# A change to a kernel

A Trainium2 kernel in raw Bass. Each change is traced through the code before it is run; then its result is given, and at the end why.

## The inputs

From the reference program:

~~~python
kernel_name = 'mk_recurrent_d1_jaxref_r8_56b3d5'
~~~

The reference program's inputs, by name, type and shape:

~~~text
L0_attn_inputs: float32 [16, 512, 128]
L0_attn_W_rkv: float32 [128, 384]
L0_attn_b_rkv: float32 [384]
L0_attn_W_o: float32 [128, 128]
L0_attn_b_o: float32 [128]
L0_attn_nu_log: float32 [128]
L0_attn_gamma_log: float32 [128]
L0_ffn_weight: float32 [128, 128]
L0_ffn_bias: float32 [128]
~~~

## The kernel

This version passes the check below. Parts that the changes do not touch are left out, as marked.

~~~python
import concourse.bass as bass
from concourse import mybir
from contextlib import ExitStack
def build(nc, x_in, w_rkv, b_rkv, w_o, b_o, nu_log, gamma_log, w_ffn, b_ffn, out):
    f32, fp8 = mybir.dt.float32, mybir.dt.float8e4
    ALU, ACT, AX = mybir.AluOpType, mybir.ActivationFunctionType, mybir.AxisListType
    SEQS, L, D = x_in.shape
    P = 128
    TPP = L // P
    W = TPP * D
    GS = 4
    NG = SEQS // GS
    TILES = GS * TPP
    QB = 32
    BPS = W // QB
    BPW = D // QB
    FP6_MAX = 7.5
    EPS_LN, EPS_SCALE, EPS_DEN = 1e-5, 1e-30, 1e-6
    FP8_SHIFT = 64.0
    DEN_SCALE = 2.0 ** -32
    LN_EXP_SET, SILU_TANH_SET = 6, 18
    x_v = x_in.rearrange("s (p j) f -> p s (j f)", j=TPP)
    out_v = out.rearrange("s (p j) f -> p s (j f)", j=TPP)
    ctx = ExitStack()
    with ctx:
# ... lines 26 to 34 left out
        stats = sb("stats", [P, TILES, 6])
        mean2 = sb("mean2", [P, TILES])
        negmean = sb("negmean", [P, TILES])
        mdiff = sb("mdiff", [P, TILES])
        m2 = sb("m2", [P, TILES])
        var = sb("var", [P, TILES])
        rstd = sb("rstd", [P, TILES])
        shift = sb("shift", [P, TILES])
        xn = sb("xn", [P, GS, W])
        absmax = sb("absmax", [P, GS * BPS])
        scale = sb("scale", [P, GS * BPS])
        iscale = sb("iscale", [P, GS * BPS])
        q = sb("q", [P, GS, W], fp8)
        xd = sb("xd", [P, GS, W])
        k = sb("k", [P, GS, W])
        kv = sb("kv", [P, GS, W])
        num = sb("num", [P, GS, W])
        den = sb("den", [P, GS, W])
        mixed = sb("mixed", [P, GS, W])
        recept = sb("recept", [P, GS, W])
        gate = sb("gate", [P, GS, W])
        wrkv_sb = sb("wrkv_sb", [P, 3 * D])
        wo_sb = sb("wo_sb", [P, D])
        wos_sb = sb("wos_sb", [P, D])
        wf_sb = sb("wf_sb", [P, D])
        wq = sb("wq", [P, D], fp8)
        wd = sb("wd", [P, D])
        wdT = sb("wdT", [P, D])
        wmax = sb("wmax", [P, BPW])
        wscale = sb("wscale", [P, BPW])
        wiscale = sb("wiscale", [P, BPW])
        ident = sb("ident", [P, P])
        cols = sb("cols", [P, 7])
        b_r, b_k, b_v, b_oc, b_f, nu, gl = (cols[:, c:c + 1] for c in range(7))
        half_br = sb("half_br", [P, 1])
        nu_gl = sb("nu_gl", [P, 1])
        exp_nu = sb("exp_nu", [P, 1])
        lam = sb("lam", [P, 1])
        gam1 = sb("gam1", [P, 1])
        gam = sb("gam", [P, 1])
        eps_ln_den = sb("eps_ln_den", [P, 1])
        minus_half = sb("minus_half", [P, TILES])
        turned_ps = [ps("turned_ps0"), ps("turned_ps1")]
        k_ps, v_ps = ps("k_ps"), ps("v_ps")
        r_ps, z_ps, s_ps, o_ps = ps("r_ps"), ps("z_ps"), ps("s_ps"), ps("o_ps")
        w_loaded = sem("w_loaded")
        cols_loaded = sem("cols_loaded")
        ident_zero = sem("ident_zero")
        ident_ready = sem("ident_ready")
        consts_ready = sem("consts_ready")
        nu_gl_ready = sem("nu_gl_ready")
        exps_ready = sem("exps_ready")
        wd_ready = sem("wd_ready")
        wdT_done = sem("wdT_done")
        wdT_ready = sem("wdT_ready")
        wos_ready = sem("wos_ready")
        wchain = sem("wchain")
        act_chain = sem("act_chain")
        x_first = [sem(f"x_first{s}") for s in range(GS)]
        x_loaded = sem("x_loaded")
        stored = sem("stored")
        stats_done = sem("stats_done")
        moments = sem("moments")
        var_ready = sem("var_ready")
        rstd_ready = sem("rstd_ready")
        shift_ready = sem("shift_ready")
        xn_ready = sem("xn_ready")
        absmax_ready = sem("absmax_ready")
        scale_ready = sem("scale_ready")
        iscale_ready = sem("iscale_ready")
        q_ready = sem("q_ready")
        xd_ready = sem("xd_ready")
        turned = sem("turned")
        turned_ready = sem("turned_ready")
        k_done = sem("k_done")
        v_done = sem("v_done")
        r_done = sem("r_done")
        z_done = sem("z_done")
        s_done = sem("s_done")
        o_done = sem("o_done")
        k_ready = sem("k_ready")
        kv_ready = sem("kv_ready")
        y2_ready = sem("y2_ready")
        y1_ready = sem("y1_ready")
        den_ready = sem("den_ready")
        num_ready = sem("num_ready")
        ln_ready = sem("ln_ready")
        inv_ready = sem("inv_ready")
        ratio_ready = sem("ratio_ready")
        recept_ready = sem("recept_ready")
        gate_ready = sem("gate_ready")
        mixed_ready = sem("mixed_ready")
# ... lines 127 to 138 stand in the diff
            n = ap.shape[1]
            return ap.rearrange("p (b i) -> p b i", i=1).to_broadcast([P, n, QB])
        @block.sync
# ... lines 142 to 147 stand in the diff
                sp.wait_ge(x_loaded, g * 16)
            with sp.Fori(0, NG) as g:
                for s in range(GS):
                    sp.wait_ge(result_ready, g * GS + (s + 1))
                    sp.dma_start(out_v[:, bass.ds(g * GS + s, 1), :].rearrange("p s n -> p (s n)"),
                                 x_all[:, seq(g, s)]).then_inc(stored, 16)
            sp.wait_ge(stored, SEQS * 16)
        @block.gpsimd
        def _(pool):
            nc.gpsimd.memset(ident[:, :], 0.0).then_inc(ident_zero, 1)
            nc.gpsimd.memset(minus_half[:, :], -0.5).then_inc(ident_zero, 1)
# ... lines 159 to 172 stand in the diff
            def ratio(g, s, first=False):
                n = g * GS + (s + 1)
                pool.wait_ge(inv_ready, n)
                pool.wait_ge(num_ready, n)
                if not first:
# ... lines 178 to 193 stand in the diff
            step(NG - 1, last=True)
# ... lines 195 to 202 stand in the diff
                    elif j == 0:
# ... lines 204 to 223 stand in the diff
                nc.vector.tensor_reduce(absmax[:, s * BPS:(s + 1) * BPS], blocks(xn[:, s, :]), AX.X, ALU.max,
                                        apply_absolute_value=True).then_inc(absmax_ready, 1)
            def block_scales(g):
                dve.wait_ge(absmax_ready, (g + 1) * GS)
                nc.vector.tensor_scalar(scale[:, :], absmax[:, :], FP8_SHIFT / FP6_MAX, FP8_SHIFT * EPS_SCALE,
                                        ALU.mult, ALU.max).then_inc(scale_ready, 1)
            def inverse_scales(g):
                dve.wait_ge(scale_ready, g + 1)
                nc.vector.reciprocal(iscale[:, :], scale[:, :]).then_inc(iscale_ready, 1)
            def quantise(g):
                dve.wait_ge(x_first[0], 16)
                dve.wait_ge(iscale_ready, g + 1)
# ... lines 236 to 242 stand in the diff
                dve.wait_ge(v_done, n)
                if not first:
                    dve.wait_ge(ratio_ready, n - GS)
                nc.vector.scalar_tensor_tensor(kv[:, s, :], v_ps[:, :], b_v, k[:, s, :], ALU.add, ALU.mult)\
                    .then_inc(kv_ready, 1)
                nc.vector.tensor_tensor_scan(den[:, s, :], lam[:, 0:1].to_broadcast([P, W]), k[:, s, :], 0.0,
                                             ALU.mult, ALU.add).then_inc(y2_ready, 1)
                dve.wait_ge(kv_ready, n)
                nc.vector.tensor_tensor_scan(num[:, s, :], lam[:, 0:1].to_broadcast([P, W]), kv[:, s, :], 0.0,
                                             ALU.mult, ALU.add).then_inc(y1_ready, 1)
                dve.wait_ge(y2_ready, n)
                nc.vector.scalar_tensor_tensor(den[:, s, :], k[:, s, :], gam[:, 0:1], den[:, s, :],
                                               ALU.mult, ALU.add).then_inc(den_ready, 1)
# ... lines 256 to 317 stand in the diff
            nc.vector.tensor_scalar(wos_sb[:, :], wo_sb[:, :], 0.5 * DEN_SCALE, None, ALU.mult)\
                .then_inc(wos_ready, 1)
            nc.vector.tensor_reduce(wmax[:, :], blocks(wf_sb[:, :]), AX.X, ALU.max, apply_absolute_value=True)\
                .then_inc(wchain, 1)
            dve.wait_ge(wchain, 1)
            nc.vector.tensor_scalar(wscale[:, :], wmax[:, :], FP8_SHIFT / FP6_MAX, FP8_SHIFT * EPS_SCALE,
                                    ALU.mult, ALU.max).then_inc(wchain, 1)
            dve.wait_ge(wchain, 2)
            nc.vector.reciprocal(wiscale[:, :], wscale[:, :]).then_inc(wchain, 1)
            dve.wait_ge(wchain, 3)
            nc.vector.tensor_tensor(blocks(wq[:, :]), blocks(wf_sb[:, :]), spread(wiscale[:, :]), ALU.mult, saturate=False)\
                .then_inc(wchain, 1)
# ... lines 330 to 367 stand in the diff
            act.wait_ge(act_chain, 1)
# ... lines 369 to 375 stand in the diff
                                               x_all[:, bass.ds(g * (GS * W) + t * D, D)], ACT.Identity,
                                               bias=shift[:, t:t + 1], scale=rstd[:, t:t + 1])
                ins.then_inc(xn_ready, 1)
            def copy_xnT(g, s):
                act.wait_ge(turned, xn_turn(g, s))
                nc.scalar.activation(xnT_all[:, seq(g, s)], turned_ps[s % 2][:, :], ACT.Copy).then_inc(turned_ready, 1)
            def copy_xdT(g, s):
                act.wait_ge(turned, xd_turn(g, s))
                nc.scalar.activation(xdT_all[:, seq(g, s)], turned_ps[s % 2][:, :], ACT.Copy).then_inc(turned_ready, 1)
            def keys(g, s):
                act.wait_ge(k_done, g * GS + (s + 1))
                nc.scalar.activation(k[:, s, :], k_ps[:, :], ACT.Exp, bias=b_k).then_inc(k_ready, 1)
            def reciprocal(g, s):
                n = g * GS + (s + 1)
                act.wait_ge(den_ready, n)
                nc.scalar.activation(den[:, s, :], den[:, s, :], ACT.Ln, bias=eps_ln_den[:, 0:1], scale=DEN_SCALE)\
# ... lines 392 to 408 stand in the diff
                if not first:
                    reciprocal(g - 1, 3)
# ... lines 411 to 458 stand in the diff
                                              ident[:, :])
                ins.then_inc(turned, 1)
            def transpose_xn(g, s):
# ... lines 462 to 510 stand in the diff
                    gates_in(g - 1, 2)
                    project(g - 1, 0)
# ... lines 513 to 520 stand in the diff
                transpose_xd(g, 1)
                values(g, 2)
                transpose_xd(g, 2)
                transpose_xd(g, 3)
                if not first:
                    untranspose(g - 1, 1)
                keys(g, 3)
# ... lines 528 to 572 stand in the diff
def kernel(**inputs):
    import numpy as _np
    import concourse.bacc as _bacc
    from concourse import mybir as _mybir
    from concourse.bass_utils import run_bass_kernel_spmd as _run
    nc = _bacc.Bacc("TRN2", target_bir_lowering=False, num_devices=1)
    arrays, args = {}, []
    for name in _INS:
        a = _np.ascontiguousarray(inputs[name])
        arrays[f"in_{name}_dram"] = a
        args.append(nc.dram_tensor(f"in_{name}_dram", a.shape, _mybir.dt.from_np(a.dtype), kind="ExternalInput").ap())
    for i, (shape, dtype) in enumerate(_OUTS):
        dt = _mybir.dt.from_np(_np.dtype(dtype))
        args.append(nc.dram_tensor(f"out_{i}_dram", shape, dt, kind="ExternalOutput").ap())
    build(nc, *args)
    r = _run(nc, [arrays], core_ids=[0])
    got = tuple(r.results[0][f"out_{i}_dram"] for i in range(len(_OUTS)))
    return got[0]
~~~

## The check

Each version is built for the chip and then run in the instruction-level simulator with its race detector on. The run must end, and the outputs must be finite and agree with the reference within bounds. A version can fail by a data race, a semaphore race, a deadlock, NaN or inf, wrong values, a read of memory that it has not written, or a refusal by the build. The simulator fills memory that was never written with NaN and refuses most reads of bytes that still belong to an earlier tile. The race detector takes semaphore waits and drains, with what follows from them, as order. Queue order serves between TensorE's matmuls and transposes, except in the row-tile case below; on another engine it does not order a compute instruction's write after an earlier compute instruction's read, whatever the distance. It also counts as data races, when nothing orders them, two engines on one PSUM bank and 32-partition quadrant, reads included; two matmuls from different row tiles of one tiling mode into one bank and quadrant; and two Pool instructions in which different Q7 cores both read or both write the same 16 partitions, the cores being counted from each operand's start partition. A wait on an engine's compute instruction covers its earlier compute instructions. Most reads of SBUF or PSUM bytes last written under another tensor's name are refused, padding included.

## Change 1, to the kernel above

~~~diff
--- before.py
+++ after.py
@@ -127,12 +127,20 @@
         gated_ready = sem("gated_ready")
         result_ready = sem("result_ready")
         block = ctx.enter_context(nc.Block())
+        def calls_before(g):
+            return g + (GS - 1)
         def seq(g, s):
             return bass.ds(g * (GS * W) + s * W, W)
         def xn_turn(g, s):
             return g * (2 * GS) + (s + 1)
         def xd_turn(g, s):
             return g * (2 * GS) + (GS + s + 1)
+        def positive(count):
+            return type(count) is not int or count > 0
+        late_recept, late_gate = xn, xd
+        late_z = [z_ps, r_ps, k_ps, v_ps]
+        late_s = [s_ps, turned_ps[0], s_ps, turned_ps[0]]
+        late_o = [o_ps, turned_ps[1], o_ps, turned_ps[1]]
         def blocks(ap):
             return ap.rearrange("p (b i) -> p b i", i=QB)
         def spread(ap):
@@ -142,6 +150,9 @@
         def _(sp):
             for s in range(GS):
                 sp.dma_start(x_all[:, s * W:(s + 1) * W], x_v[:, s, :]).then_inc(x_first[s], 16)
+            sp.dma_start(wrkv_sb[:, :], w_rkv).then_inc(w_loaded, 16)
+            sp.dma_start(wf_sb[:, :], w_ffn).then_inc(w_loaded, 16)
+            sp.dma_start(wo_sb[:, :], w_o).then_inc(w_loaded, 16)
             for g in range(1, NG):
                 sp.dma_start(x_all[:, g * GS * W:(g + 1) * GS * W].rearrange("p (s n) -> p s n", s=GS),
                              x_v[:, g * GS:(g + 1) * GS, :]).then_inc(x_loaded, 16)
@@ -159,14 +170,23 @@
             pool.wait_ge(ident_zero, 2)
             nc.gpsimd.affine_select(out=ident[:, :], in_=ident[:, :], compare_op=ALU.not_equal, fill=1.0, base=0,
                                     pattern=[[-1, P]], channel_multiplier=1).then_inc(ident_ready, 1)
-            def inv_std(g):
-                pool.wait_ge(var_ready, g + 1)
-                nc.gpsimd.tensor_tensor(rstd[:, :], var[:, :], minus_half[:, :], ALU.pow).then_inc(rstd_ready, 1)
-                pool.wait_ge(rstd_ready, g + 1)
-                nc.gpsimd.tensor_tensor(shift[:, :], negmean[:, :], rstd[:, :], ALU.mult).then_inc(shift_ready, 1)
+            def inv_std(lo, hi, calls):
+                pool.wait_ge(var_ready, calls + 1)
+                nc.gpsimd.tensor_tensor(rstd[:, lo:hi], var[:, lo:hi], minus_half[:, lo:hi], ALU.pow)\
+                    .then_inc(rstd_ready, 1)
+                pool.wait_ge(rstd_ready, calls + 1)
+                nc.gpsimd.tensor_tensor(shift[:, lo:hi], negmean[:, lo:hi], rstd[:, lo:hi], ALU.mult)\
+                    .then_inc(shift_ready, 1)
             def dequantise(g):
+                if type(g) is int and g == 0:
+                    for s in range(GS):
+                        pool.wait_ge(q_ready, s + 1)
+                        nc.gpsimd.tensor_tensor(blocks(xd[:, s, :]), blocks(q[:, s, :]),
+                                                spread(scale[:, s * BPS:(s + 1) * BPS]), ALU.mult)\
+                            .then_inc(xd_ready, 1)
+                    return
                 pool.wait_ge(ident_ready, 1)
-                pool.wait_ge(q_ready, g + 1)
+                pool.wait_ge(q_ready, calls_before(g) + 1)
                 nc.gpsimd.tensor_tensor(blocks(xd[:, :, :].rearrange("p s n -> p (s n)")),
                                         blocks(q[:, :, :].rearrange("p s n -> p (s n)")),
                                         spread(scale[:, :]), ALU.mult).then_inc(xd_ready, 1)
@@ -178,16 +198,20 @@
                     pool.wait_ge(s_done, n - GS)
                 nc.gpsimd.tensor_tensor(mixed[:, s, :], num[:, s, :], den[:, s, :], ALU.mult).then_inc(ratio_ready, 1)
             def step(g, first=False, last=False):
-                if not last:
-                    inv_std(g + 1)
+                if not (first or last):
+                    inv_std(0, TILES, calls_before(g + 1))
+                if first:
+                    dequantise(0)
                 if not first:
                     ratio(g - 1, GS - 1, first=type(g) is int and g == 1)
                 for s in range(GS - 1):
                     ratio(g, s, first)
                 if not last:
                     dequantise(g + 1)
-            inv_std(0)
-            dequantise(0)
+            for s in range(GS):
+                inv_std(s * TPP, (s + 1) * TPP, s)
+            pool.wait_ge(xn_ready, GS)
+            inv_std(0, TILES, calls_before(1))
             step(0, first=True)
             with pool.Fori(1, NG - 1) as g:
                 step(g)
@@ -195,8 +219,8 @@
             ratio(NG - 1, GS - 1)
         @block.vector
         def _(dve):
-            def statistics(g):
-                for j in range(TILES):
+            def statistics(g, lo, hi, calls):
+                for j in range(lo, hi):
                     if type(g) is int and g == 0:
                         if j % TPP == 0:
                             dve.wait_ge(x_first[j // TPP], 16)
@@ -204,20 +228,21 @@
                         dve.wait_ge(x_loaded, g * 16)
                     ins = nc.vector.bn_stats(stats[:, j, :], x_all[:, bass.ds(g * (GS * W) + j * D, D)])
                 ins.then_inc(stats_done, 1)
-                dve.wait_ge(stats_done, g + 1)
-                nc.vector.tensor_tensor(mdiff[:, :], stats[:, :, 1], stats[:, :, 4], ALU.subtract)\
-                    .then_inc(moments, 1)
-                nc.vector.tensor_tensor(m2[:, :], stats[:, :, 2], stats[:, :, 5], ALU.add).then_inc(moments, 1)
-                nc.vector.tensor_tensor(mean2[:, :], stats[:, :, 1], stats[:, :, 4], ALU.add).then_inc(moments, 1)
-                dve.wait_ge(moments, g * 5 + 1)
-                nc.vector.scalar_tensor_tensor(mdiff[:, :], mdiff[:, :], D / 4.0, mdiff[:, :], ALU.mult, ALU.mult)\
-                    .then_inc(moments, 1)
-                dve.wait_ge(moments, g * 5 + 3)
-                nc.vector.tensor_scalar(negmean[:, :], mean2[:, :], -0.5, None, ALU.mult)
-                dve.wait_ge(moments, g * 5 + 4)
-                nc.vector.tensor_tensor(m2[:, :], m2[:, :], mdiff[:, :], ALU.add).then_inc(moments, 1)
-                dve.wait_ge(moments, g * 5 + 5)
-                nc.vector.tensor_scalar(var[:, :], m2[:, :], 1.0 / D, EPS_LN, ALU.mult, ALU.add)\
+                dve.wait_ge(stats_done, calls + 1)
+                even_mean, odd_mean = stats[:, lo:hi, 1], stats[:, lo:hi, 4]
+                even_m2, odd_m2 = stats[:, lo:hi, 2], stats[:, lo:hi, 5]
+                nc.vector.tensor_tensor(mdiff[:, lo:hi], even_mean, odd_mean, ALU.subtract).then_inc(moments, 1)
+                nc.vector.tensor_tensor(m2[:, lo:hi], even_m2, odd_m2, ALU.add).then_inc(moments, 1)
+                nc.vector.tensor_tensor(mean2[:, lo:hi], even_mean, odd_mean, ALU.add).then_inc(moments, 1)
+                dve.wait_ge(moments, calls * 5 + 1)
+                nc.vector.scalar_tensor_tensor(mdiff[:, lo:hi], mdiff[:, lo:hi], D / 4.0, mdiff[:, lo:hi],
+                                               ALU.mult, ALU.mult).then_inc(moments, 1)
+                dve.wait_ge(moments, calls * 5 + 3)
+                nc.vector.tensor_scalar(negmean[:, lo:hi], mean2[:, lo:hi], -0.5, None, ALU.mult)
+                dve.wait_ge(moments, calls * 5 + 4)
+                nc.vector.tensor_tensor(m2[:, lo:hi], m2[:, lo:hi], mdiff[:, lo:hi], ALU.add).then_inc(moments, 1)
+                dve.wait_ge(moments, calls * 5 + 5)
+                nc.vector.tensor_scalar(var[:, lo:hi], m2[:, lo:hi], 1.0 / D, EPS_LN, ALU.mult, ALU.add)\
                     .then_inc(var_ready, 1)
             def block_maxima(g, s):
                 dve.wait_ge(xn_ready, g * GS + (s + 1))
@@ -236,7 +261,8 @@
                 for s in range(GS):
                     ins = nc.vector.tensor_tensor(blocks(q[:, s, :]), blocks(xn[:, s, :]),
                                                   spread(iscale[:, s * BPS:(s + 1) * BPS]), ALU.mult, saturate=False)
-                ins.then_inc(q_ready, 1)
+                    if s == GS - 1 or type(g) is int and g == 0:
+                        ins.then_inc(q_ready, 1)
             def mix(g, s, first=False):
                 n = g * GS + (s + 1)
                 dve.wait_ge(k_ready, n)
@@ -256,62 +282,101 @@
                 dve.wait_ge(y1_ready, n)
                 nc.vector.scalar_tensor_tensor(num[:, s, :], kv[:, s, :], gam[:, 0:1], num[:, s, :],
                                                ALU.mult, ALU.add).then_inc(num_ready, 1)
-            def receive(g, s):
+            def receive(g, s, recept=recept):
                 n = g * GS + (s + 1)
                 dve.wait_ge(recept_ready, n)
                 dve.wait_ge(ratio_ready, n)
                 nc.vector.scalar_tensor_tensor(mixed[:, s, :], recept[:, s, :], 1.0, mixed[:, s, :], ALU.add, ALU.mult)\
                     .then_inc(mixed_ready, 1)
-            def gating(g, s):
+            def gating(g, s, s_ps=s_ps, gate=gate):
                 n = g * GS + (s + 1)
                 dve.wait_ge(gate_ready, n)
                 dve.wait_ge(s_done, n)
                 nc.vector.scalar_tensor_tensor(gate[:, s, :], s_ps[:, :], b_oc, gate[:, s, :], ALU.add, ALU.mult)\
                     .then_inc(gated_ready, 1)
-            def residual(g, s):
+            def residual(g, s, o_ps=o_ps):
                 dve.wait_ge(o_done, g * GS + (s + 1))
                 nc.vector.tensor_tensor(x_all[:, seq(g, s)], o_ps[:, :], x_all[:, seq(g, s)], ALU.add)\
                     .then_inc(result_ready, 1)
-            def step(g, first=False, last=False):
-                if not last:
-                    statistics(g + 1)
-                if not first:
-                    receive(g - 1, 0)
-                mix(g, 0, first)
-                if not first:
-                    gating(g - 1, 0)
-                    receive(g - 1, 1)
-                mix(g, 1, first)
-                if not first:
-                    residual(g - 1, 0)
-                    gating(g - 1, 1)
-                    receive(g - 1, 2)
-                mix(g, 2, first)
-                if not first:
-                    residual(g - 1, 1)
-                    gating(g - 1, 2)
-                    receive(g - 1, 3)
-                if not last:
-                    block_maxima(g + 1, 0)
-                    block_maxima(g + 1, 1)
-                mix(g, 3, first)
-                if not first:
-                    residual(g - 1, 2)
-                    gating(g - 1, 3)
-                if not last:
-                    block_maxima(g + 1, 2)
-                    block_maxima(g + 1, 3)
-                    block_scales(g + 1)
-                if not first:
-                    residual(g - 1, 3)
-                if not last:
-                    inverse_scales(g + 1)
-                    quantise(g + 1)
-            statistics(0)
+            def first_step():
+                mix(0, 0, first=True)
+                for s in range(GS):
+                    block_maxima(0, s)
+                block_scales(0)
+                inverse_scales(0)
+                quantise(0)
+                mix(0, 1, first=True)
+                mix(0, 2, first=True)
+                block_maxima(1, 0)
+                block_maxima(1, 1)
+                mix(0, 3, first=True)
+                block_maxima(1, 2)
+                block_maxima(1, 3)
+                block_scales(1)
+                inverse_scales(1)
+                quantise(1)
+            def step(g):
+                statistics(g + 1, 0, TILES, calls_before(g + 1))
+                receive(g - 1, 0)
+                mix(g, 0)
+                gating(g - 1, 0)
+                receive(g - 1, 1)
+                mix(g, 1)
+                residual(g - 1, 0)
+                gating(g - 1, 1)
+                receive(g - 1, 2)
+                mix(g, 2)
+                residual(g - 1, 1)
+                gating(g - 1, 2)
+                receive(g - 1, 3)
+                block_maxima(g + 1, 0)
+                block_maxima(g + 1, 1)
+                mix(g, 3)
+                residual(g - 1, 2)
+                gating(g - 1, 3)
+                block_maxima(g + 1, 2)
+                block_maxima(g + 1, 3)
+                block_scales(g + 1)
+                inverse_scales(g + 1)
+                quantise(g + 1)
+                residual(g - 1, 3)
+            def last_step(g):
+                mix(g, 0)
+                receive(g - 1, 0)
+                mix(g, 1)
+                gating(g - 1, 0)
+                receive(g - 1, 1)
+                mix(g, 2)
+                residual(g - 1, 0)
+                gating(g - 1, 1)
+                receive(g - 1, 2)
+                mix(g, 3)
+                residual(g - 1, 1)
+                gating(g - 1, 2)
+                receive(g - 1, 3)
+                receive(g, 0, late_recept)
+                residual(g - 1, 2)
+                gating(g - 1, 3)
+                receive(g, 1, late_recept)
+                receive(g, 2, late_recept)
+                residual(g - 1, 3)
+                gating(g, 0, late_s[0], late_gate)
+                receive(g, 3, late_recept)
+                gating(g, 1, late_s[1], late_gate)
+                residual(g, 0, late_o[0])
+                gating(g, 2, late_s[2], late_gate)
+                residual(g, 1, late_o[1])
+                gating(g, 3, late_s[3], late_gate)
+                residual(g, 2, late_o[2])
+                residual(g, 3, late_o[3])
+            for s in range(GS):
+                statistics(0, s * TPP, (s + 1) * TPP, s)
             nc.vector.memset(eps_ln_den[:, :], EPS_DEN * DEN_SCALE).then_inc(consts_ready, 1)
-            dve.wait_ge(cols_loaded, 7 * 16)
+            dve.wait_ge(cols_loaded, 5 * 16)
             nc.vector.tensor_tensor(nu_gl[:, :], nu, gl, ALU.add).then_inc(nu_gl_ready, 1)
             nc.vector.tensor_scalar(half_br[:, :], b_r, 0.5, None, ALU.mult).then_inc(consts_ready, 1)
+            dve.wait_ge(shift_ready, GS)
+            statistics(1, 0, TILES, calls_before(1))
             dve.wait_ge(exps_ready, 1)
             nc.vector.tensor_scalar(gam[:, :], gam1[:, :], -1.0, None, ALU.add).then_inc(consts_ready, 1)
             dve.wait_ge(w_loaded, 3 * 16)
@@ -330,38 +395,23 @@
             dve.wait_ge(wchain, 4)
             nc.vector.tensor_tensor(blocks(wd[:, :]), blocks(wq[:, :]), spread(wscale[:, :]), ALU.mult)\
                 .then_inc(wd_ready, 1)
-            for s in range(GS):
-                block_maxima(0, s)
-            block_scales(0)
-            inverse_scales(0)
-            quantise(0)
             dve.wait_ge(exps_ready, 2)
             dve.wait_ge(consts_ready, 3)
-            step(0, first=True)
+            first_step()
             with dve.Fori(1, NG - 1) as g:
                 step(g)
-            step(NG - 1, last=True)
-            for i in range(GS + 2):
-                if i < GS:
-                    receive(NG - 1, i)
-                if 0 <= i - 1 < GS:
-                    gating(NG - 1, i - 1)
-                if 0 <= i - 2 < GS:
-                    residual(NG - 1, i - 2)
+            last_step(NG - 1)
         @block.scalar
         def _(act):
             def load_set(n):
                 act.add_instruction(mybir.InstLoadActFuncSet(
                     name=nc.get_next_instruction_name(), engine=mybir.EngineType.Activation, act_func_set_id=n,
                     ins=[], outs=[]))
-            for i, (dst, src) in enumerate((
-                    (b_r, b_rkv[0:D]), (b_k, b_rkv[D:2 * D]), (b_v, b_rkv[2 * D:3 * D]), (b_oc, b_o), (b_f, b_ffn),
-                    (nu, nu_log), (gl, gamma_log))):
+            load_set(LN_EXP_SET)
+            for dst, src in ((nu, nu_log), (gl, gamma_log), (b_oc, b_o), (b_f, b_ffn)):
                 act.dma_start(dst, src.rearrange("(p a) -> p a", a=1)).then_inc(cols_loaded, 16)
-            act.dma_start(wrkv_sb[:, :], w_rkv).then_inc(w_loaded, 16)
-            act.dma_start(wo_sb[:, :], w_o).then_inc(w_loaded, 16)
-            act.dma_start(wf_sb[:, :], w_ffn).then_inc(w_loaded, 16)
-            load_set(LN_EXP_SET)
+            with nc.allow_non_contiguous_dma(reason="three columns of 128"):
+                act.dma_start(cols[:, 0:3], b_rkv.rearrange("(c p) -> p c", p=P)).then_inc(cols_loaded, 16)
             act.wait_ge(nu_gl_ready, 1)
             nc.scalar.activation(gam1[:, :], nu_gl[:, :], ACT.Exp).then_inc(exps_ready, 1)
             nc.scalar.activation(exp_nu[:, :], nu, ACT.Exp).then_inc(act_chain, 1)
@@ -369,7 +419,7 @@
             nc.scalar.activation(lam[:, :], exp_nu[:, :], ACT.Exp, scale=-1.0).then_inc(exps_ready, 1)
             act.wait_ge(consts_ready, 2)
             def normalise(g, s):
-                act.wait_ge(shift_ready, g + 1)
+                act.wait_ge(shift_ready, s + 1 if type(g) is int and g == 0 else calls_before(g) + 1)
                 for j in range(TPP):
                     t = s * TPP + j
                     ins = nc.scalar.activation(xn[:, s, j * D:(j + 1) * D],
@@ -392,17 +442,18 @@
                     .then_inc(ln_ready, 1)
                 act.wait_ge(ln_ready, n)
                 nc.scalar.activation(den[:, s, :], den[:, s, :], ACT.Exp, scale=-1.0).then_inc(inv_ready, 1)
-            def gates(g, s):
-                n = g * GS + (s + 1)
-                act.wait_ge(r_done, n)
+            def receptance(g, s, recept=recept):
+                act.wait_ge(r_done, g * GS + (s + 1))
                 nc.scalar.activation(recept[:, s, :], r_ps[:, :], ACT.Tanh, bias=half_br[:, 0:1], scale=0.5)\
                     .then_inc(recept_ready, 1)
-                act.wait_ge(z_done, n)
+            def gates(g, s, z_ps=z_ps, gate=gate):
+                act.wait_ge(z_done, g * GS + (s + 1))
                 nc.scalar.activation(gate[:, s, :], z_ps[:, :], ACT.Silu, bias=b_f).then_inc(gate_ready, 1)
-            def step(g, first=False, last=False):
+            def step(g, first=False):
                 if not first:
                     load_set(SILU_TANH_SET)
                     for s in range(GS):
+                        receptance(g - 1, s)
                         gates(g - 1, s)
                     load_set(LN_EXP_SET)
                 keys(g, 2)
@@ -411,48 +462,58 @@
                 copy_xdT(g, 0)
                 reciprocal(g, 0)
                 copy_xdT(g, 1)
-                if not last:
-                    normalise(g + 1, 0)
+                normalise(g + 1, 0)
                 copy_xdT(g, 2)
-                if not last:
-                    normalise(g + 1, 1)
+                normalise(g + 1, 1)
                 copy_xdT(g, 3)
                 keys(g, 3)
                 reciprocal(g, 1)
-                if not last:
-                    normalise(g + 1, 2)
-                    copy_xnT(g + 1, 0)
-                    normalise(g + 1, 3)
-                    copy_xnT(g + 1, 1)
-                    copy_xnT(g + 1, 2)
-                    keys(g + 1, 0)
-                    copy_xnT(g + 1, 3)
+                normalise(g + 1, 2)
+                copy_xnT(g + 1, 0)
+                normalise(g + 1, 3)
+                copy_xnT(g + 1, 1)
+                copy_xnT(g + 1, 2)
+                keys(g + 1, 0)
+                copy_xnT(g + 1, 3)
                 reciprocal(g, 2)
-                if not last:
-                    keys(g + 1, 1)
-            act.wait_ge(wdT_done, 1)
-            nc.scalar.activation(wdT[:, :], o_ps[:, 0:D], ACT.Copy).then_inc(wdT_ready, 1)
+                keys(g + 1, 1)
+            def last_step(g):
+                keys(g, 2)
+                reciprocal(g - 1, 3)
+                keys(g, 3)
+                load_set(SILU_TANH_SET)
+                for s in range(GS):
+                    receptance(g - 1, s)
+                    gates(g - 1, s)
+                    copy_xdT(g, s)
+                for s in range(GS):
+                    receptance(g, s, late_recept)
+                load_set(LN_EXP_SET)
+                for s in range(GS):
+                    reciprocal(g, s)
+                load_set(SILU_TANH_SET)
+                for s in range(GS):
+                    gates(g, s, late_z[s], late_gate)
             for s in range(GS):
                 normalise(0, s)
                 if s:
                     copy_xnT(0, s - 1)
-            keys(0, 0)
+                if s == 2:
+                    keys(0, 0)
             copy_xnT(0, GS - 1)
             keys(0, 1)
+            act.wait_ge(wdT_done, 1)
+            nc.scalar.activation(wdT[:, :], o_ps[:, 0:D], ACT.Copy).then_inc(wdT_ready, 1)
             step(0, first=True)
             with act.Fori(1, NG - 1) as g:
                 step(g)
-            step(NG - 1, last=True)
-            reciprocal(NG - 1, GS - 1)
-            load_set(SILU_TANH_SET)
-            for s in range(GS):
-                gates(NG - 1, s)
+            last_step(NG - 1)
         @block.tensor
         def _(pe):
             def in_time(bank):
                 return bank[:, :].rearrange("f (p j) -> f p j", j=TPP)
             def transpose(source, s, turn):
-                if type(turn) is not int or turn > 2:
+                if positive(turn - 2):
                     pe.wait_ge(turned_ready, turn - 2)
                 for j in range(TPP):
                     ins = nc.tensor.transpose(in_time(turned_ps[s % 2])[:, :, j], source[:, s, j * D:(j + 1) * D],
@@ -462,49 +523,58 @@
                 pe.wait_ge(xn_ready, g * GS + (s + 1))
                 transpose(xn, s, xn_turn(g, s))
             def transpose_xd(g, s):
-                pe.wait_ge(xd_ready, g + 1)
+                pe.wait_ge(xd_ready, s + 1 if type(g) is int and g == 0 else calls_before(g) + 1)
                 transpose(xd, s, xd_turn(g, s))
             def keys(g, s):
                 n = g * GS + (s + 1)
                 pe.wait_ge(turned_ready, xn_turn(g, s))
-                if type(n) is not int or n > 1:
+                if positive(n - 1):
                     pe.wait_ge(k_ready, n - 1)
                 nc.tensor.matmul(k_ps[:, :], wrkv_sb[:, D:2 * D], xnT_all[:, seq(g, s)], start=True, stop=True)\
                     .then_inc(k_done, 1)
             def values(g, s):
                 n = g * GS + (s + 1)
                 pe.wait_ge(turned_ready, xn_turn(g, s))
-                if type(n) is not int or n > 1:
+                if positive(n - 1):
                     pe.wait_ge(kv_ready, n - 1)
                 nc.tensor.matmul(v_ps[:, :], wrkv_sb[:, 2 * D:3 * D], xnT_all[:, seq(g, s)], start=True, stop=True)\
                     .then_inc(v_done, 1)
-            def gates_in(g, s):
-                n = g * GS + (s + 1)
-                if s:
+            def previous(g, s):
+                return s > 0 or type(g) is int and g > 0
+            def receptance(g, s):
+                n = g * GS + (s + 1)
+                if previous(g, s):
                     pe.wait_ge(recept_ready, n - 1)
                 nc.tensor.matmul(r_ps[:, :], wrkv_sb[:, 0:D], xnT_all[:, seq(g, s)], start=True, stop=True)\
                     .then_inc(r_done, 1)
+            def ffn(g, s, z_ps=z_ps, free=gate_ready):
+                n = g * GS + (s + 1)
                 pe.wait_ge(turned_ready, xd_turn(g, s))
-                if s:
+                if free is not gate_ready:
+                    pe.wait_ge(free, NG * GS)
+                elif previous(g, s):
                     pe.wait_ge(gate_ready, n - 1)
                 nc.tensor.matmul(z_ps[:, :], wdT[:, :], xdT_all[:, seq(g, s)], start=True, stop=True)\
                     .then_inc(z_done, 1)
-            def project(g, s):
+            def gates_in(g, s):
+                receptance(g, s)
+                ffn(g, s)
+            def project(g, s, s_ps=s_ps, back=1):
                 n = g * GS + (s + 1)
                 pe.wait_ge(mixed_ready, n)
-                if s:
-                    pe.wait_ge(gated_ready, n - 1)
+                if previous(g, s):
+                    pe.wait_ge(gated_ready, n - back)
                 nc.tensor.matmul(s_ps[:, :], wos_sb[:, :], mixed[:, s, :], start=True, stop=True).then_inc(s_done, 1)
-            def untranspose(g, s):
+            def untranspose(g, s, o_ps=o_ps, gate=gate, back=1):
                 n = g * GS + (s + 1)
                 pe.wait_ge(gated_ready, n)
-                if s:
-                    pe.wait_ge(result_ready, n - 1)
+                if previous(g, s):
+                    pe.wait_ge(result_ready, n - back)
                 for j in range(TPP):
                     ins = nc.tensor.transpose(o_ps[:, j * D:(j + 1) * D],
                                               gate[:, s, :].rearrange("f (p j) -> f p j", j=TPP)[:, :, j], ident[:, :])
                 ins.then_inc(o_done, 1)
-            def step(g, first=False, last=False):
+            def step(g, first=False):
                 if not first:
                     gates_in(g - 1, 0)
                     gates_in(g - 1, 1)
@@ -513,8 +583,8 @@
                 values(g, 1)
                 if not first:
                     gates_in(g - 1, 3)
+                keys(g, 2)
                 transpose_xd(g, 0)
-                keys(g, 2)
                 if not first:
                     untranspose(g - 1, 0)
                     project(g - 1, 1)
@@ -528,45 +598,72 @@
                 if not first:
                     project(g - 1, 2)
                 values(g, 3)
-                if not last:
-                    transpose_xn(g + 1, 0)
-                    transpose_xn(g + 1, 1)
+                transpose_xn(g + 1, 0)
+                transpose_xn(g + 1, 1)
                 if not first:
                     untranspose(g - 1, 2)
                     project(g - 1, 3)
-                if not last:
-                    keys(g + 1, 0)
-                    transpose_xn(g + 1, 2)
-                    transpose_xn(g + 1, 3)
-                    values(g + 1, 0)
-                    keys(g + 1, 1)
+                keys(g + 1, 0)
+                transpose_xn(g + 1, 2)
+                transpose_xn(g + 1, 3)
+                values(g + 1, 0)
                 if not first:
                     untranspose(g - 1, 3)
+                keys(g + 1, 1)
+            def last_step(g):
+                keys(g, 2)
+                values(g, 1)
+                keys(g, 3)
+                gates_in(g - 1, 0)
+                transpose_xd(g, 0)
+                gates_in(g - 1, 1)
+                transpose_xd(g, 1)
+                project(g - 1, 0)
+                values(g, 2)
+                gates_in(g - 1, 2)
+                transpose_xd(g, 2)
+                untranspose(g - 1, 0)
+                project(g - 1, 1)
+                gates_in(g - 1, 3)
+                transpose_xd(g, 3)
+                values(g, 3)
+                receptance(g, 0)
+                untranspose(g - 1, 1)
+                project(g - 1, 2)
+                receptance(g, 1)
+                receptance(g, 2)
+                receptance(g, 3)
+                untranspose(g - 1, 2)
+                project(g - 1, 3)
+                ffn(g, 0)
+                ffn(g, 1, late_z[1], recept_ready)
+                ffn(g, 2, late_z[2], k_ready)
+                ffn(g, 3, late_z[3], kv_ready)
+                untranspose(g - 1, 3)
+                project(g, 0, late_s[0])
+                project(g, 1, late_s[1])
+                untranspose(g, 0, late_o[0], late_gate)
+                project(g, 2, late_s[2], back=2)
+                untranspose(g, 1, late_o[1], late_gate)
+                project(g, 3, late_s[3], back=2)
+                untranspose(g, 2, late_o[2], late_gate, back=2)
+                untranspose(g, 3, late_o[3], late_gate, back=2)
             pe.wait_ge(ident_ready, 1)
-            pe.wait_ge(wd_ready, 1)
-            nc.tensor.transpose(o_ps[:, 0:D], wd[:, :], ident[:, :]).then_inc(wdT_done, 1)
             pe.wait_ge(w_loaded, 3 * 16)
-            pe.wait_ge(wos_ready, 1)
-            pe.wait_ge(wdT_ready, 1)
             for s in range(GS):
                 transpose_xn(0, s)
                 if s == 0:
                     keys(0, 0)
                     values(0, 0)
             keys(0, 1)
+            pe.wait_ge(wd_ready, 1)
+            nc.tensor.transpose(o_ps[:, 0:D], wd[:, :], ident[:, :]).then_inc(wdT_done, 1)
+            pe.wait_ge(wos_ready, 1)
+            pe.wait_ge(wdT_ready, 1)
             step(0, first=True)
             with pe.Fori(1, NG - 1) as g:
                 step(g)
-            step(NG - 1, last=True)
-            for s in range(GS + 1):
-                if s < GS:
-                    if s == 0:
-                        gates_in(NG - 1, s)
-                    if s + 1 < GS:
-                        gates_in(NG - 1, s + 1)
-                    project(NG - 1, s)
-                if s:
-                    untranspose(NG - 1, s - 1)
+            last_step(NG - 1)
 _INS = ["L0_attn_inputs", "L0_attn_W_rkv", "L0_attn_b_rkv", "L0_attn_W_o", "L0_attn_b_o", "L0_attn_nu_log",
         "L0_attn_gamma_log", "L0_ffn_weight", "L0_ffn_bias"]
 _OUTS = [((16, 512, 128), "float32")]
~~~

### Trace

1. Hunks, in order.
 - Helpers: `calls_before(g)=g+3`, `positive`, late aliases (`xn`, `xd`, PSUM banks r, k, v, turned).
 - Sync: three weight DMAs arrive, `w_loaded`.
 - Pool: `inv_std` sliced by `lo:hi`; `dequantise(0)` per sequence; `inv_std` for group 1 in the prologue.
 - DVE: `statistics` sliced; per-sequence `q_ready` for group 0; `first_step`, `step`, `last_step`; statistics(1) early.
 - ACT: column DMAs cut to five; `gates` split; `wdT` copy later; `last_step`.
 - PE: `gates_in` split, `previous`, `back`, reordered step, `last_step`, `wdT` transpose later.

2. Sizes: the output is 16x512x128, so NG=4, GS=4, TPP=4, W=512, TILES=16. The loops run g=1,2; `last_step` has g=3. No SBUF or PSUM tensor is added.

3. Loads. Do the totals match? `w_loaded` gets 3x16 and the waits are `3 * 16`. `cols_loaded` gets four plus one DMAs, and DVE waits `5 * 16`. Columns 0:3 from `"(c p) -> p c"` put b_r, b_k, b_v at 0, 1, 2. The strided source is wrapped in `allow_non_contiguous_dma`. ACT reads `nu` and `b_k` after `nu_gl_ready`, which follows the DVE wait. Closed.

4. Statistics counters. Group 0 makes calls 0..3, group 1 call 4, group g call g+3. Each call adds five to `moments`; waits are calls*5+1, +3, +4, +5, matching mdiff, mean2, squared mdiff, final m2. Can call 4 overwrite what call 3 still reads? `dve.wait_ge(shift_ready, GS)` follows four `var_ready` increments, and that covers all earlier DVE reads of stats, mdiff, m2, mean2. It also covers Pool's reads of `var` and `negmean`. Calls 0..3 use disjoint columns. In the loop, statistics(g+1) follows `block_maxima(g, ...)`, whose `xn_ready` follows `shift_ready` for g.

5. rstd and shift. Could Pool overwrite group 0's while ACT normalises? `pool.wait_ge(xn_ready, GS)` stands before `inv_std(0, TILES, calls_before(1))`. That call waits `var_ready` 5. Loop trips g=1,2 call it for groups 2 and 3, after `dequantise(g)`, whose `q_ready` follows all of `xn_ready` for g. ACT waits `s + 1` for group 0 and g+4 later: 5, 6, 7. Counts agree.

6. q and xd. `q_ready` is 4 after group 0, then 5, 6, 7; `xd_ready` likewise. Pool waits `calls_before(g) + 1` = 5 for g=1. Does quantise(1) overwrite q while Pool reads group 0? mix(0,3) stands before it and waits `k_ready` 4; ACT's keys(0,3) follows copy_xdT(0,3), which needs turned 8 and therefore `xd_ready` 4. `scale` is covered by the same chain, and dequantise(1) by `q_ready` 5.
 Does normalise(1,0) overwrite xn[0] too early, now that q comes in parts? It follows copy_xdT(0,1), so q parts 0 and 1 are done. normalise(1,1) follows copy_xdT(0,2), and normalise(1,2) follows copy_xdT(0,3). Each index is already consumed.

7. Prologue for deadlock. PE: transpose 0, keys(0,0), values(0,0), transpose 1. ACT: normalise 0, 1, copy 0, normalise 2, copy 1, keys(0,0). Copy 1 needs turned 2, which PE reaches after `turned_ready` 1. ACT then finishes keys(0,1) and waits `wdT_done`; PE waits `wd_ready`, which DVE gives without any need of step 0. DVE's mix(0,0) needs k_ready 1 and v_done 1, both available. Then quantise(0) feeds Pool, PE transposes, and values(0,1) waits only `kv_ready` 1. mix(0,2), block_maxima(1,0..1), mix(0,3) follow ACT's order of keys, copies and normalise. No cycle.

8. Loop trip g=2. PE now runs untranspose(1,3) before keys(3,1). It needs `gated_ready` 8 from DVE's gating(1,3), after mix(2,3), and `result_ready` 7, from residual(1,2) before it. Neither needs keys(3,1).
 DVE's residual(g-1,3) moved to the end. `previous(g, 0)` is false for a register, so untranspose(g-1,0) has no result wait: is o_ps free? It waits `gated_ready` from gating(g-1,0), queued after residual(g-2,3); the check says such a wait covers earlier instructions. project(g-1,0) is covered likewise through receive. For r_ps and z_ps, the preceding untranspose(g-2,3) waited on gating, hence on `gate_ready`, behind the last tanh and silu reads.

9. Last step, waits by number. PE keys(3,2) needs k_ready 14 from ACT's keys(3,1) in step 2; values(3,1) needs kv_ready 13 from mix(3,0). gates_in(2,0) waits recept 8 and gate 8. transpose_xd(3,0) has turn 29 and waits turned_ready 27. gates_in(2,1) waits 9 and 9, given by ACT's first trip. project(2,0) needs mixed 9, from DVE's receive(2,0).
 transpose_xd(3,2) needs turned_ready 29, which ACT's copy_xdT(3,0) gives. gates_in(2,3) needs 11, from receptance/gates(2,2). values(3,3) needs kv_ready 15, from mix(3,2), which stands after receive(2,1) and before residual(2,0). receptance(3,0..3) wait 12..15. untranspose(2,2) needs gated 11, after mix(3,3), whose v_done 16 is already issued. All predecessors sit earlier.
 untranspose(2,3) needs gating(2,3), behind receive(3,0): ratio_ready 13 needs inv_ready 13, from ACT's reciprocal(3,0) after the tanh block. That block needs only r_done 16. Does a mix overwrite data Pool still reads? mix(3,s) waits `ratio_ready, n - GS`.

10. Late SBUF aliases. ACT writes `xn` as late recept after copy_xdT(3,3), so turned 32, xd_ready 7 and quantise(3)'s reads are past. `xd` as late gate is written behind z_done 13, after PE's transposes of xd. Both are fp32 [P,GS,W], written under their own names before DVE or PE reads them.

11. Late PSUM aliases. ffn(3,1) on r_ps waits recept_ready 16; ffn(3,2) on k_ps waits k_ready 16; ffn(3,3) on v_ps waits kv_ready 16. Each is the bank's last reader. project(3,1) on turned_ps[0] waits mixed 14, which follows recept 14, queued on ACT after copy_xdT(3,3). That also covers turned_ps[1].
 With `back=2`: project(3,2) reuses s_ps and waits gated 13, its reader gating(3,0). project(3,3) waits gated 14, gating(3,1). untranspose(3,2) waits result 13, residual(3,0); untranspose(3,3) waits 14, residual(3,1). The alternation has period two, so the numbers fit.

12. Tail order. DVE: gating 0, receive 3, gating 1, residual 0, gating 2, residual 1, gating 3, residual 2, residual 3. PE: project 0, project 1 (gated 13), untranspose 0, project 2, untranspose 1 (result 13), project 3, untranspose 2, untranspose 3. gating(3,1) needs project 1; residual 0 needs untranspose 0; gating 2 needs project 2; residual 1 needs untranspose 1; gating 3 needs project 3. It runs through.

13. Tables. copy_xdT under the silu set uses Copy; the Trainium skill's ScalarE page says such cheap functions are in every set. The Ln and Exp reciprocals are bracketed by `load_set(LN_EXP_SET)`, and Silu by its reload.

14. Weighing. No fault was found. The riskiest accesses are the late PSUM banks, closed by `pe.wait_ge(free, NG * GS)` and the `back=2` waits. The strided bias load is the main dependence on builder behaviour. The forecast is a pass.

Verdict before the run: it passes the check (chance of passing: 88 in 100).

### Result

The version passed the check.

## Why change 1 passed

A near version failed with a data race:

~~~text
RaceCondition: Single-core race (core 0)
WRITE(negmean) without proper synchronization with prior op READ(negmean) which is Pool instruction #10, but this WRITE is only synchronized with Pool instructions through #4.
Prior Instruction I-142 :  PL TensorTensor wait:S[rstd_ready]>=1 out=[dt.float32@shift_set:[[16, 128], [1, 4]]] in=[dt.float32@negmean_set:[[16, 128], [1, 4]], dt.float32@rstd_set:[[16, 128], [1, 4]]] op=AluOpType.mult  update:S[shift_ready]++1
[cut]
~~~

From that version to this one:

~~~diff
--- before.py
+++ after.py
@@ -211,4 +211,5 @@
             for s in range(GS):
                 inv_std(s * TPP, (s + 1) * TPP, s)
+            pool.wait_ge(xn_ready, GS)
             inv_std(0, TILES, calls_before(1))
             step(0, first=True)
@@ -375,4 +376,5 @@
             nc.vector.tensor_tensor(nu_gl[:, :], nu, gl, ALU.add).then_inc(nu_gl_ready, 1)
             nc.vector.tensor_scalar(half_br[:, :], b_r, 0.5, None, ALU.mult).then_inc(consts_ready, 1)
+            dve.wait_ge(shift_ready, GS)
             statistics(1, 0, TILES, calls_before(1))
             dve.wait_ge(exps_ready, 1)
~~~

It holds because group 1's statistics were moved into the prologue together with the wait they need.

`statistics(1, 0, TILES, calls_before(1))` rewrites all 16 columns of `stats`, `mdiff`, `m2`, `mean2`, `negmean` and `var`. Pool still reads four-column slices of `var` and `negmean` for group 0. `dve.wait_ge(shift_ready, GS)` stands directly before it. All four `shift` multiplies, the last readers of `negmean`, must finish first.

The near version lacks that line. Its message names a write of `negmean` against Pool's read, `wait:S[rstd_ready]>=1`, four columns wide, updating `shift_ready`. That is `inv_std` call 0. The write is likely call 4's `negmean` instruction, ordered only through Pool instruction #4 while the read is #10.

The other added line, `pool.wait_ge(xn_ready, GS)`, keeps `inv_std(0, TILES, calls_before(1))` from overwriting `rstd` and `shift` while ACT normalises group 0. The printed message shows no race there; omitting this line alone was not run.

The deciding rule is the check's: semaphore waits count as order, and a wait on an engine's compute instruction covers its earlier compute instructions. The pass settles the simulator, not a chip.

The trace in hindsight. The forecast was right. Steps 4 and 5 decided it: they found both added waits and said what each protects, including Pool's reads of `var` and `negmean`.

Step 7 is false in "values(0,1) waits only `kv_ready` 1". `values` also has `pe.wait_ge(turned_ready, xn_turn(g, s))`, which is 2 for (0,1). ACT's `copy_xnT(0, 1)` has already been issued by then, so no cycle appears and the conclusion stands.

Step 10's "Both are fp32" rests on the left-out definition of `sb`.

The result settles, in the simulator, the strided bias load that step 14 left to the builder, and the late PSUM and SBUF aliases of steps 10 to 12.

To carry over. When a later group's statistics are hoisted into a prologue that shares single-buffered scratch, find the last reader on each other engine and check that a wait that covers that reader stands before the first overwrite.
